# Smaller decay ring with a late group of states, double-buffered dt, state 0's output product moved to the vector engine, and an earlier hand-over of the transposed normalised input

A Trainium2 kernel in raw Bass, reviewed for correctness before it was run.

## The reference

~~~python
import numpy as np
import jax
import jax.numpy as jnp
def _softmax(x, axis=-1):
    return jax.nn.softmax(x, axis=axis)
def _gelu(x):
    return jax.nn.gelu(x, approximate=True)
def _silu(x):
    return jax.nn.silu(x)
def _sigmoid(x):
    return jax.nn.sigmoid(x)
def _layernorm(x, axis=-1, eps=1e-05):
    m = jnp.mean(x, axis=axis, keepdims=True)
    v = jnp.var(x, axis=axis, keepdims=True)
    return (x - m) / jnp.sqrt(v + eps)
def _scatter_add(tgt, idx, src, axis=0):
    return tgt.at[idx].add(src)
def _segment_sum(src, seg, n):
    return jax.ops.segment_sum(src, seg, n)
kernel_name = 'mk_macaron_d1_jaxref_r8_e6e42c'
def setup_inputs(seed: int=0):
    np.random.seed(seed)
    _w = jnp.asarray
    def _L0_attn_setup():
        import jax, jax.numpy as jnp
        import numpy as np
        H = 128
        D_IN = 256
        N = 16
        K = 4
        R = 128
        EPS = 1e-06
        def _rmsnorm(x, w):
            var = jnp.mean(jnp.square(x), axis=-1, keepdims=True)
            return x * jax.lax.rsqrt(var + EPS) * w
        def _selective_scan(x, dt, Bm, Cm, A_log, D_param):
            A = -jnp.exp(A_log)
            def step(h, inp):
                dt_t, B_t, C_t, x_t = inp
                dA = jnp.exp(dt_t[..., None] * A[None])
                h = dA * h + (dt_t * x_t)[..., None] * B_t[:, None, :]
                y = jnp.einsum('bdn,bn->bd', h, C_t)
                return (h, y)
            B_, L_, d = x.shape
            h0 = jnp.zeros((B_, d, A.shape[1]), jnp.float32)
            xs = (dt.swapaxes(0, 1), Bm.swapaxes(0, 1), Cm.swapaxes(0, 1), x.swapaxes(0, 1))
            _, ys = jax.lax.scan(step, h0, xs)
            return ys.swapaxes(0, 1) + D_param * x
        key = jax.random.key(seed)
        ks = jax.random.split(key, 12)
        B, L = (2, 256)
        s = lambda *sh: 1.0 / np.sqrt(sh[-1])
        inp = {'x': jax.random.normal(ks[0], (B, L, H), jnp.float32), 'norm_w': jnp.ones((H,), jnp.float32), 'in_proj_w': jax.random.normal(ks[1], (2 * D_IN, H), jnp.float32) * s(H), 'conv_w': jax.random.normal(ks[2], (D_IN, 1, K), jnp.float32) * s(K), 'conv_b': jnp.zeros((D_IN,), jnp.float32), 'x_proj_w': jax.random.normal(ks[3], (R + 2 * N, D_IN), jnp.float32) * s(D_IN), 'dt_proj_w': jax.random.normal(ks[4], (D_IN, R), jnp.float32) * D_IN ** (-0.5), 'dt_proj_b': jax.random.uniform(ks[5], (D_IN,), jnp.float32, 0.001, 0.1), 'A_log': jnp.log(jnp.broadcast_to(jnp.arange(1, N + 1, dtype=jnp.float32), (D_IN, N))), 'D_param': jnp.ones((D_IN,), jnp.float32), 'out_proj_w': jax.random.normal(ks[6], (H, D_IN), jnp.float32) * s(D_IN)}
        return inp
    _L0_attn_in = _L0_attn_setup()
    def _L0_ffn_setup():
        import jax, jax.numpy as jnp
        import numpy as np
        H = 128
        I = 128
        E = 8
        key = jax.random.key(seed)
        ks = jax.random.split(key, 8)
        s = 0.02
        x = jax.random.normal(ks[0], (4, 256, H), dtype=jnp.float32)
        Wg = jax.random.normal(ks[1], (H, E), dtype=jnp.float32) * s
        bg = jnp.zeros((E,), dtype=jnp.float32)
        W1 = jax.random.normal(ks[2], (E, H, I), dtype=jnp.float32) * s
        b1 = jnp.zeros((E, I), dtype=jnp.float32)
        W2 = jax.random.normal(ks[3], (E, I, H), dtype=jnp.float32) * s
        b2 = jnp.zeros((E, H), dtype=jnp.float32)
        return {'x': x, 'Wg': Wg, 'bg': bg, 'W1': W1, 'b1': b1, 'W2': W2, 'b2': b2}
    _L0_ffn_in = _L0_ffn_setup()
    _d = {'L0_attn_x': _L0_attn_in['x'], 'L0_attn_norm_w': _L0_attn_in['norm_w'], 'L0_attn_in_proj_w': _L0_attn_in['in_proj_w'], 'L0_attn_conv_w': _L0_attn_in['conv_w'], 'L0_attn_conv_b': _L0_attn_in['conv_b'], 'L0_attn_x_proj_w': _L0_attn_in['x_proj_w'], 'L0_attn_dt_proj_w': _L0_attn_in['dt_proj_w'], 'L0_attn_dt_proj_b': _L0_attn_in['dt_proj_b'], 'L0_attn_A_log': _L0_attn_in['A_log'], 'L0_attn_D_param': _L0_attn_in['D_param'], 'L0_attn_out_proj_w': _L0_attn_in['out_proj_w'], 'L0_ffn_Wg': _L0_ffn_in['Wg'], 'L0_ffn_bg': _L0_ffn_in['bg'], 'L0_ffn_W1': _L0_ffn_in['W1'], 'L0_ffn_b1': _L0_ffn_in['b1'], 'L0_ffn_W2': _L0_ffn_in['W2'], 'L0_ffn_b2': _L0_ffn_in['b2']}
    _x0 = _d['L0_attn_x']
    _d['L0_attn_x'] = jax.random.normal(jax.random.fold_in(jax.random.key(seed), 1), (32, 256, 128), dtype=_x0.dtype)
    del _x0
    return _d
def reference(L0_attn_x, L0_attn_norm_w, L0_attn_in_proj_w, L0_attn_conv_w, L0_attn_conv_b, L0_attn_x_proj_w, L0_attn_dt_proj_w, L0_attn_dt_proj_b, L0_attn_A_log, L0_attn_D_param, L0_attn_out_proj_w, L0_ffn_Wg, L0_ffn_bg, L0_ffn_W1, L0_ffn_b1, L0_ffn_W2, L0_ffn_b2):
    def _L0_attn_ref(x, norm_w, in_proj_w, conv_w, conv_b, x_proj_w, dt_proj_w, dt_proj_b, A_log, D_param, out_proj_w):
        import jax, jax.numpy as jnp
        import numpy as np
        H = 128
        D_IN = 256
        N = 16
        K = 4
        R = 128
        EPS = 1e-06
        def _rmsnorm(x, w):
            var = jnp.mean(jnp.square(x), axis=-1, keepdims=True)
            return x * jax.lax.rsqrt(var + EPS) * w
        def _selective_scan(x, dt, Bm, Cm, A_log, D_param):
            A = -jnp.exp(A_log)
            def step(h, inp):
                dt_t, B_t, C_t, x_t = inp
                dA = jnp.exp(dt_t[..., None] * A[None])
                h = dA * h + (dt_t * x_t)[..., None] * B_t[:, None, :]
                y = jnp.einsum('bdn,bn->bd', h, C_t)
                return (h, y)
            B_, L_, d = x.shape
            h0 = jnp.zeros((B_, d, A.shape[1]), jnp.float32)
            xs = (dt.swapaxes(0, 1), Bm.swapaxes(0, 1), Cm.swapaxes(0, 1), x.swapaxes(0, 1))
            _, ys = jax.lax.scan(step, h0, xs)
            return ys.swapaxes(0, 1) + D_param * x
        residual = x
        xn = _rmsnorm(x, norm_w)
        xz = xn @ in_proj_w.T
        x_path, z_path = jnp.split(xz, 2, axis=-1)
        xc = x_path.swapaxes(1, 2)
        xc = jax.lax.conv_general_dilated(xc, conv_w, window_strides=(1,), padding=[(K - 1, 0)], feature_group_count=D_IN, dimension_numbers=('NCH', 'OIH', 'NCH'))
        xc = xc + conv_b[None, :, None]
        x_path = jax.nn.silu(xc.swapaxes(1, 2))
        x_dbl = x_path @ x_proj_w.T
        dt_x, Bm, Cm = (x_dbl[..., :R], x_dbl[..., R:R + N], x_dbl[..., R + N:])
        dt = jax.nn.softplus(dt_x @ dt_proj_w.T + dt_proj_b)
        y = _selective_scan(x_path.astype(jnp.float32), dt.astype(jnp.float32), Bm.astype(jnp.float32), Cm.astype(jnp.float32), A_log.astype(jnp.float32), D_param.astype(jnp.float32))
        y = y.astype(x.dtype) * jax.nn.silu(z_path)
        return y @ out_proj_w.T + residual
    def _L0_ffn_ref(x, Wg, bg, W1, b1, W2, b2):
        import jax, jax.numpy as jnp
        import numpy as np
        H = 128
        I = 128
        E = 8
        B, S, Hd = x.shape
        xf = x.reshape(-1, Hd)
        logits = xf @ Wg + bg
        gates = jax.nn.softmax(logits, axis=-1)
        idx = jnp.argmax(gates, axis=-1)
        h = jax.nn.gelu(jnp.einsum('th,ehi->tei', xf, W1) + b1, approximate=False)
        y = jnp.einsum('tei,eih->teh', h, W2) + b2
        out = jnp.take_along_axis(y, idx[:, None, None], axis=1)[:, 0, :]
        return out.reshape(B, S, Hd)
    x = L0_attn_x
    x = x + 0.5 * _L0_ffn_ref(_layernorm(x, axis=-1), L0_ffn_Wg, L0_ffn_bg, L0_ffn_W1, L0_ffn_b1, L0_ffn_W2, L0_ffn_b2)
    x = x + _L0_attn_ref(_layernorm(x, axis=-1), L0_attn_norm_w, L0_attn_in_proj_w, L0_attn_conv_w, L0_attn_conv_b, L0_attn_x_proj_w, L0_attn_dt_proj_w, L0_attn_dt_proj_b, L0_attn_A_log, L0_attn_D_param, L0_attn_out_proj_w)
    x = x + 0.5 * _L0_ffn_ref(_layernorm(x, axis=-1), L0_ffn_Wg, L0_ffn_bg, L0_ffn_W1, L0_ffn_b1, L0_ffn_W2, L0_ffn_b2)
    return x
_drawn_inputs = setup_inputs
def setup_inputs(seed=0):
    import zlib
    import numpy as np
    out = dict(_drawn_inputs(seed))
    spreads = {'L0_attn_norm_w': (1.0, 0.2),
     'L0_attn_conv_b': (0.0, 0.1),
     'L0_attn_D_param': (1.0, 0.2),
     'L0_ffn_bg': (0.0, 0.1),
     'L0_ffn_b1': (0.0, 0.8),
     'L0_ffn_b2': (0.0, 0.1)}
    factors = {'L0_attn_dt_proj_b': 8.0, 'L0_ffn_W1': 2.864}
    for name, (base, spread) in spreads.items():
        noise = np.random.default_rng([zlib.crc32(name.encode()), seed]).standard_normal(out[name].shape)
        drawn = base * np.exp(spread * noise) if base else spread * noise
        out[name] = jnp.asarray(drawn.astype(out[name].dtype))
    for name, factor in factors.items():
        out[name] = (out[name] * factor).astype(out[name].dtype)
    return out
~~~

## The kernel before

This version passed the check below.

Parts that the change does not touch are left out, as marked.

~~~python
from contextlib import ExitStack
import concourse.bass as bass
import numpy as np
from concourse import mybir
F32 = mybir.dt.float32
BF16 = mybir.dt.bfloat16
ALU = mybir.AluOpType
ACT = mybir.ActivationFunctionType
AX_X = mybir.AxisListType.X
P = 128
H = 128
L = 256
NTOK = 32 * L
CH = 2 * L
NB = CH // L
J = CH // P
NCH = NTOK // CH
DI = 256
HF = DI // P
N = 16
SLOTS = N
K = 4
R = 128
E = 8
BIG = 1.0e30
XR = 8
HR = 8
LN_EPS, RMS_EPS = 1e-5, 1e-6
FIRST, LAST = -3, NCH + 1
LOOP0, LOOP1 = 3, NCH - 3
G_SEQ = [("oh_f1", 1, 2), ("oh_f2", 0, -2), ("x1", 1, 1), ("x0", 0, 1), ("z0", 0, 1), ("z1", 1, 1),
         ("dtx", 0, 1), ("out", 1, -1), ("y_f1", 0, 2), ("bc", 1, 1), ("dt0", 0, 1), ("dt1", 0, 1),
         ("ln_f1", 1, 3), ("gate_f1", 1, 3), ("y_f2", 0, -2), ("ln_f2", 1, -1), ("gate_f2", 1, -1),
         ("ln_p", 0, 2)]
G_AT = {name: (bank, off) for name, bank, off in G_SEQ}
UNITS = [0, 1, 2, 2, 1, 2, 1, 2, 1, 1, 2, 1, 0, 0, 0, 0]
assert sum(UNITS) == 2 * E
POOL_C = (0, 2, 4, 6, 8, 10, 12, 14)
Q = 4
FRONT = {0: 3, 1: -1}
EXPERT = {0: 2, 1: -2}
def g_uses(i, name):
    bank = G_AT[name][0]
    n = sum(0 <= k + off < NCH for k in range(FIRST, i) for _, b, off in G_SEQ if b == bank)
    for other, b, off in G_SEQ:
        if other == name:
            return n
        n += b == bank and 0 <= i + off < NCH
G_EACH = [sum(b == bank for _, b, _ in G_SEQ) for bank in range(2)]
class Iteration:
    def __init__(self, i0, turn=None):
        self.i0, self.turn = i0, turn
    def value(self, at_i0, each):
        return at_i0 if self.turn is None else at_i0 + 2 * each * self.turn
    def has(self, off):
        return 0 <= self.i0 + off < NCH
    def wait(self, eng, sem, off, each, k):
        n = each * (self.i0 + off) + k
        if n > 0:
            eng.wait_ge(sem, self.value(n, each))
    def wait_full(self, eng, g_full, name):
        bank = G_AT[name][0]
        eng.wait_ge(g_full[bank], self.value(g_uses(self.i0, name) + 1, G_EACH[bank]))
    def wait_read(self, eng, g_free, name):
        bank = G_AT[name][0]
        eng.wait_ge(g_free[bank], self.value(g_uses(self.i0, name) + 1, G_EACH[bank]))
    def wait_free(self, eng, g_free, name):
        bank, n = G_AT[name][0], g_uses(self.i0, name)
        if n > 0:
            eng.wait_ge(g_free[bank], self.value(n, G_EACH[bank]))
    def before(self):
        return Iteration(self.i0 - 1, self.turn)
    def tiles(self, off, j=0, n=J):
        return bass.ds(self.value(J * (self.i0 + off) + j, J) % (J * XR), n)
def schedule(eng, body):
    for i in range(FIRST, LOOP0):
# ... lines 77 to 84 left out
NP, NV = on_pool(N), N - on_pool(N)
# ... lines 86 to 88 left out
def macaron_kernel(nc, x, winT, wxT, wdtT, woT, norm_w, conv_w, conv_b, dt_b, a_log, d_param,
                   wg, bg, w1, b1, w2, b2, ident, rank, pick, diag, block, out):
    with ExitStack() as ctx:
        def sb(name, shape, dt=F32):
            return ctx.enter_context(nc.sbuf_tensor(name, shape, dt))
        def psum(name, shape):
            return ctx.enter_context(nc.psum_tensor(name, shape, F32))
        def sem(name):
            return ctx.enter_context(nc.semaphore(name))
        X = sb("X", [P, XR * J, H])
# ... lines 99 to 107 left out
        A = sb("A", [P, HF, N])
        D = sb("D", [P, HF])
# ... lines 110 to 128 left out
        xn = sb("xn", [P, 2, J, H])
        xnT = sb("xnT", [P, 2, CH])
        lg = sb("lg", [P, 2, J, E])
        eq = sb("eq", [P, 2, J, E])
        mx = sb("mx", [P, 2, 2, J])
        oh = sb("oh", [P, 2, J, 3, E], BF16)
        ohT = sb("ohT", [3 * E, 2, CH], BF16)
        hs = sb("hs", [P, 2, CH])
        yT = sb("yT", [P, CH])
        xrT = yT
        xp = sb("xp", [P, HF, NB, K - 1 + L])
        xs = sb("xs", [P, 2, HF, NB, L])
        zs = sb("zs", [P, 2, HF, CH])
        T3 = sb("T3", [3 * 2 * N, 2, CH], BF16)
        sp = sb("sp", [P, HF, CH])
        dt = sb("dt", [P, HF, NB, L])
        dtx = sb("dtx", [P, 2, HF, CH])
        dA = sb("dA", [P, N, HF, NB, L])
        hb = sb("hb", [P, HR, HF, CH])
        pair = sb("pair", [P, 3, HF, CH])
        cs = sb("cs", [P, 2, CH])
        y2 = sb("y2", [P, HF, CH])
        set_buf = [hb[0:3 * E, k].rearrange("p h t -> p (h t)") for k in range(3)]
        Diag = set_buf[0].rearrange("p (e i) -> p e i", e=E)
        Block = set_buf[1].rearrange("p (e i) -> p e i", e=E)
        b_raw = set_buf[2][:, 0:2 * P].rearrange("p (n i) -> p n i", n=2)
        b_rest = set_buf[2][:, 2 * P:4 * P].rearrange("p (n i) -> p n i", n=2)
        xr = sp[:, 0, :].rearrange("p (j h) -> p j h", j=J)
        xn_p = sp[:, 1, :].rearrange("p (j h) -> p j h", j=J)
        dxs = y2[:, 0, :]
        t_rest = y2[0:3 * 2 * N, 1, :]
        G = [psum(f"G{b}", [P, CH]) for b in range(2)]
        PH = psum("PH", [P, CH])
        PY = psum("PY", [P, CH])
        PB = psum("PB", [P, CH])
        PC = psum("PC", [P, CH])
        Y = psum("Y", [P, HF, CH])
# ... lines 166 to 172 left out
        x_out = sem("x_out")
        g_full = [sem(f"g{b}_full") for b in range(2)]
        g_free = [sem(f"g{b}_free") for b in range(2)]
        names = ["f1", "f2", "p"]
        stats = [sem(f"stats_{w}") for w in names]
# ... lines 178 to 220 left out
        N_ZERO = 7
        N_SET = 9
# ... lines 223 to 243 left out
        def _(pe):
            pe.wait_ge(set_up, N_SET)
            pe.wait_ge(weights_in, 16 * len(loads))
            def transposes(it, name, src):
                b = G_AT[name][0]
                it.wait_free(pe, g_free, name)
                for j in range(J):
                    last = nc.tensor.transpose(G[b][:, P * j:P * (j + 1)], src(j), Id[:, :])
                last.then_inc(g_full[b], 1)
            def product(it, name, rows, terms, wait=True):
                b = G_AT[name][0]
                it.wait_free(pe, g_free, name)
                for k, (lhsT, rhs) in enumerate(terms):
                    last = nc.tensor.matmul(G[b][0:rows, :], lhsT, rhs, start=k == 0, stop=k == len(terms) - 1)
                last.then_inc(g_full[b], 1)
            def first_product(it, w, e):
                off = EXPERT[w]
                if e == 0:
                    it.wait_read(pe, g_free, f"oh_f{w + 1}")
                    if w == 1 and it.has(EXPERT[0]):
                        it.wait(pe, gelu[0], EXPERT[0], E, E)
                else:
                    it.wait(pe, gelu[w], off, E, e)
# ... lines 267 to 282 left out
            def y_transposes(it, w):
                it.wait(pe, y_copied[w], EXPERT[w], 1, 1)
                transposes(it, f"y_f{w + 1}", lambda j: yT[:, P * j:P * (j + 1)])
            def broadcast_b(it, off, n):
# ... lines 287 to 289 left out
                it.wait(pe, bx, off, N, n)
                nc.tensor.matmul(PB[:, :], Pick[:, n:n + 1].broadcast_to([3 * 2 * N, P]), T3[:, c, :], start=True, stop=True).then_inc(b_full, 1)
            def broadcast_c(it, n):
                if (n - 1) % N in POOL_C:
                    it.wait(pe, c_copied, 0, NP, on_pool(n))
                else:
                    it.wait(pe, prod, 0, NV, n - on_pool(n))
                nc.tensor.matmul(PC[:, :], Pick[:, N + n:N + n + 1].broadcast_to([3 * 2 * N, P]), T3[:, it.i0 % 2, :], start=True, stop=True) \
                    .then_inc(c_full, 1)
            def sum_states(it, off, q):
# ... lines 300 to 306 left out
                for h in range(HF):
                    last = nc.tensor.matmul(Y[:, h, :], Id[:, :], pair[:, q % 2, h, :],
                                            start=False, stop=q == N // Q - 1)
                last.then_inc(summed, 1)
            def body(it):
                waiting = []
                def next_unit(units):
                    if units:
                        w, e = units.pop(0)
                        if it.has(EXPERT[w]):
                            first_product(it, w, e)
                            waiting.append((w, e))
                            if len(waiting) > 1:
                                second_product(it, *waiting.pop(0))
                    elif waiting and (not slot_units(s) or waiting[0] == (0, E - 1) and not it.has(EXPERT[1])):
                        second_product(it, *waiting.pop(0))
                for s in range(SLOTS):
# ... lines 324 to 326 left out
                    for w in range(2):
                        if s == 0 and it.has(EXPERT[w]):
                            name = f"oh_f{w + 1}"
                            b = G_AT[name][0]
                            it.wait(pe, gate[w], EXPERT[w], 5, 5)
                            it.wait_free(pe, g_free, name)
                            for j in range(J):
                                last = nc.tensor.transpose(Gb[b][0:3 * E, P * j:P * (j + 1)],
                                                           oh[:, w, j].rearrange("p r e -> p (r e)"), Idb[:, :])
                            last.then_inc(g_full[b], 1)
                    c = (it.i0 + 1) % 2
                    xsc = xs[:, c].rearrange("p h b l -> p h (b l)")
                    next_unit(units)
                    if s == 1 and it.has(1):
                        it.before().wait_read(pe, g_free, "ln_p")
                        product(it, "x1", P, [(Win[:, P:2 * P], xrT[:, :])])
                    if s == 3 and it.has(1):
# ... lines 344 to 356 left out
                    if s == 1 and it.has(1):
                        product(it, "x0", P, [(Win[:, 0:P], xrT[:, :])])
                    if s == 3 and it.has(1):
                        product(it, "z1", P, [(Win[:, 3 * P:4 * P], xrT[:, :])])
                    if s == 6 and it.has(-1):
                        it.wait(pe, gated, -1, 1, 1)
                        it.wait_free(pe, g_free, "out")
                        for j in range(J):
                            for h in range(HF):
                                last = nc.tensor.matmul(G[1][:, P * j:P * (j + 1)], y2[:, h, P * j:P * (j + 1)],
                                                        Wo[:, h, :], start=h == 0, stop=h == HF - 1)
                        last.then_inc(g_full[1], 1)
                    if s == 7 and it.has(2):
                        y_transposes(it, 0)
                    if s == 8 and it.has(1):
                        product(it, "bc", 3 * 2 * N, [(Wbc[:, h, :], xsc[:, h, :]) for h in range(HF)])
                    if s in (9, 10) and it.has(1):
                        h = s - 9
                        it.wait_read(pe, g_free, "dtx")
                        product(it, f"dt{h}", P, [(Wdt[:, P * h:P * (h + 1)], dxs[:, :])])
                    if s == 12 and it.has(-2):
                        y_transposes(it, 1)
                    for w in range(2):
                        if s == (10, 13)[w] and it.has(FRONT[w]):
                            it.wait(pe, normed[w], FRONT[w], 1, 1)
                            transposes(it, f"ln_f{w + 1}", lambda j: xn[:, w, j, :])
                        if s == (12, 14)[w] and it.has(FRONT[w]):
                            name = f"gate_f{w + 1}"
                            b = G_AT[name][0]
                            it.wait_read(pe, g_free, f"ln_f{w + 1}")
                            for j in range(J):
                                last = nc.tensor.matmul(G[b][:, E * j:E * (j + 1)], xnT[:, w, P * j:P * (j + 1)],
                                                        Wg[:, :], start=True, stop=True)
                            last.then_inc(g_full[b], 1)
                    if s == 15 and it.has(2):
                        it.wait(pe, rms_normed, 2, 1, 1)
                        transposes(it, "ln_p", lambda j: xr[:, j, :])
            schedule(pe, body)
        @blk.scalar
        def _(act):
            act.wait_ge(weights_in, 16 * len(loads))
            nc.scalar.activation(A[:, :, :], A[:, :, :], ACT.Exp).then_inc(a_exp, 1)
            act.wait_ge(set_up, N_SET)
            act.wait_ge(zeroed, N_ZERO)
            def copy_out(it, name, dst, rows=P):
                b = G_AT[name][0]
                it.wait_full(act, g_full, name)
                nc.scalar.copy(dst, G[b][0:rows, :]).then_inc(g_free[b], 1)
            def y_copy(it, w):
                off = EXPERT[w]
                it.wait(act, w2_done[w], off, E, E)
                if w == 1 and it.has(2):
                    it.wait_full(act, g_full, "y_f1")
                if w == 0 and it.has(-3):
                    it.before().wait_full(act, g_full, "y_f2")
                if w == 1 and not it.has(2) and it.has(-3):
                    it.before().wait_full(act, g_full, "y_f2")
                if w == 0 and not it.has(-3) and it.has(1):
                    it.before().wait_full(act, g_full, "y_f1")
                nc.scalar.copy(yT[:, :], PY[:, :]).then_inc(y_copied[w], 1)
            def decays(it, states):
                for n in states:
                    it.wait(act, scan, 0, N, n + 1)
                    for h in range(HF):
                        nc.scalar.activation(dA[:, n, h, :, 1:L], dt[:, h, :, 1:L], ACT.Exp,
                                             scale=A[:, h, n:n + 1]).then_inc(decay, 1)
            def body(it):
                c = (it.i0 + 1) % 2
                for s in range(SLOTS):
                    if s in POOL_C and it.has(0):
                        k = on_pool(s)
                        it.wait(act, c_full, 0, N, s + 1)
                        it.wait(act, prod_p, 0, NP, k - 1)
                        nc.scalar.copy(cs[:, k % 2, :], PC[:, :]).then_inc(c_copied, 1)
                    for w, e in slot_units(s):
                        if it.has(EXPERT[w]):
                            if e >= 2:
                                it.wait(act, w2_done[w], EXPERT[w], E, e - 1)
                            it.wait(act, pre_act[w], EXPERT[w], E, e + 1)
                            nc.scalar.activation(hs[:, e % 2, :], PH[:, :], ACT.Gelu).then_inc(gelu[w], 1)
                            if w == 1 and e == 1 and it.has(EXPERT[0]):
                                y_copy(it, 0)
                    if s == 7 and it.has(EXPERT[0]) and not it.has(EXPERT[1]):
                        y_copy(it, 0)
                    if s == 0 and it.has(1):
                        before = it.before()
                        before.wait_full(act, g_full, "ln_p")
                        nc.scalar.copy(xrT[:, :], G[0][:, :]).then_inc(g_free[0], 1)
                    if s == 2 and it.has(1):
                        it.wait(act, conv, 1, 2 * (K - 1), 0)
                        for h in (1, 0):
                            it.wait_full(act, g_full, f"x{h}")
                            src = G[h][:, :].rearrange("p (b l) -> p b l", b=NB)
                            nc.scalar.copy(xp[:, h, :, K - 1:K - 1 + L], src)
                            nc.scalar.activation(xs[:, c, h], src, ACT.Identity, scale=Wc[:, h, K - 1:K],
                                                 bias=Bc[:, h:h + 1]).then_inc(g_free[h], 1)
                    if s == 5 and it.has(1):
                        it.wait(act, gated, -1, 1, 1)
                        for h in range(HF):
                            it.wait_full(act, g_full, f"z{h}")
                            nc.scalar.activation(zs[:, c, h, :], G[h][:, :], ACT.Silu).then_inc(g_free[h], 1)
                        it.wait(act, conv, 1, 2 * (K - 1), 2 * (K - 1))
                        nc.scalar.activation(xs[:, c], xs[:, c], ACT.Silu).then_inc(silu_x, 1)
                    if s == 7 and it.has(1):
                        if it.has(-1):
                            it.wait_full(act, g_full, "out")
                        copy_out(it, "dtx", dxs[:, :])
                    if s == 9 and it.has(1):
                        it.wait(act, prod, -1, NV, NV)
                        it.wait_full(act, g_full, "bc")
                        nc.scalar.copy(T3[:, c, :], G[1][0:3 * 2 * N, :]).then_inc(t_part, 1)
                    if s == 11 and it.has(1):
                        it.wait_read(act, g_free, "bc")
                        nc.scalar.copy(T3[0:2 * 2 * N, c, :], t_rest[0:2 * 2 * N, :]).then_inc(t_part, 1)
                    if s in (9, 10) and it.has(1):
                        h = s - 9
                        if h == 0:
                            it.wait(act, residual, 1, 1, 1)
                            it.wait(act, decay, 0, HF * N, HF * N)
                        it.wait_full(act, g_full, f"dt{h}")
                        nc.scalar.activation(dt[:, h].rearrange("p b l -> p (b l)"), G[0][:, :], ACT.Relu,
                                             bias=Bdt[:, h:h + 1]).then_inc(relu, 1)
                        nc.scalar.activation(sp[:, h, :], G[0][:, :], ACT.Abs, bias=Bdt[:, h:h + 1]) \
                            .then_inc(g_free[0], 1)
                    if s == 11 and it.has(FRONT[0]):
                        copy_out(it, "ln_f1", xnT[:, 0, :])
                    if s == 12 and it.has(EXPERT[1]):
                        y_copy(it, 1)
                    if s == 12 and it.has(1):
                        it.wait_read(act, g_free, "dt1")
                        nc.scalar.activation(sp[:, :, :], sp[:, :, :], ACT.Exp, scale=-1.0).then_inc(soft, 1)
                        it.wait(act, soft, 1, 2, 1)
                        nc.scalar.activation(sp[:, :, :], sp[:, :, :], ACT.Ln, bias=1.0).then_inc(soft, 1)
                    if s == 13 and it.has(FRONT[1]):
                        copy_out(it, "ln_f2", xnT[:, 1, :])
                    if s == 13 and it.has(1):
                        it.wait(act, dt_ready, 1, 1, 1)
                    if it.has(1) and s >= 13:
                        decays(it, {13: range(0, 5), 14: range(5, 10), 15: range(10, N)}[s])
            schedule(act, body)
        @blk.vector
        def _(dve):
            nc.vector.memset(dA[:, :, :, :, 0:1], 0.0).then_inc(zeroed, 1)
            nc.vector.memset(xp[:, :, :, 0:K - 1], 0.0).then_inc(zeroed, 1)
            nc.vector.memset(half[:, :], -0.5).then_inc(zeroed, 1)
            nc.vector.memset(eps[:, 0], LN_EPS).then_inc(zeroed, 1)
            nc.vector.memset(eps[:, 1], RMS_EPS).then_inc(zeroed, 1)
            nc.vector.memset(ticket[:, 0:1], 0.0).then_inc(zeroed, 1)
            dve.wait_ge(weights_in, 16 * len(loads))
            nc.vector.tensor_copy(Idb[:, :], Id[:, :]).then_inc(zeroed, 1)
            dve.wait_ge(a_exp, 1)
            nc.vector.tensor_scalar(A[:, :, :], A[:, :, :], -1.0, None, ALU.mult).then_inc(set_up, 1)
            nc.vector.tensor_scalar(Win[:, :], Win[:, :], Wn[:, 0:1], None, ALU.mult).then_inc(set_up, 1)
            nc.vector.tensor_copy(b_part[:, :, :], b_raw[:, :, :]).then_inc(set_up, 1)
            for h in range(HF):
                last = nc.vector.tensor_scalar(Dd[:, h, :], Id[:, :], D[:, h:h + 1], None, ALU.mult)
            last.then_inc(set_up, 1)
            dve.wait_ge(set_up, 4)
            nc.vector.tensor_tensor(b_rest[0:2 * E], b_raw[0:2 * E], b_part[0:2 * E], ALU.subtract).then_inc(set_up, 1)
# ... lines 516 to 520 left out
            nc.vector.tensor_tensor(Diag[:, :, :], Diag[:, :, :],
                                    b_part[:, 0:1, :].broadcast_to([3 * E, E, P]), ALU.mult).then_inc(set_up, 1)
            dve.wait_ge(set_up, 8)
            nc.vector.tensor_tensor(Lm[:, :, :], Diag[:, :, :], Block[:, :, :], ALU.add).then_inc(set_up, 1)
            dve.wait_ge(set_up, N_SET)
            dve.wait_ge(zeroed, N_ZERO)
            def norm_stats(it, w, off):
# ... lines 528 to 530 left out
                for j in range(J):
                    last = nc.vector.bn_stats(stat[:, w, j, :], X[:, it.tiles(off, j, 1), :])
                last.then_inc(stats[w], 1)
                it.wait(dve, stats[w], off, 1, 1)
                it.wait(dve, scale_ready[w], off, 1, 0)
                nc.vector.tensor_copy(ticket[:, 1:2], ticket[:, 0:1])
                for j in range(J):
                    last = nc.vector.bn_aggr(mv[:, w, j, :], stat[:, w, j, :])
                last.then_inc(moments[w], 1)
            def normalize(it, w, off, dst, scale, done):
                for j in range(J):
                    last = nc.vector.tensor_scalar(dst[:, j:j + 1, :], X[:, it.tiles(off, j, 1), :],
                                                   mv[:, w, j, 0:1], scale[:, j:j + 1], ALU.subtract, ALU.mult)
                last.then_inc(done, 1)
            def state_bx(it, off, n):
                c = (it.i0 + off) % 2
                if n == 0:
                    it.wait(dve, dtx_ready, off, 1, 1)
                it.wait(dve, b_full, off, N, n + 1)
                it.wait(dve, paired, off, N // 2, (n - HR) // 2 + 1)
                nc.vector.tensor_tensor(hb[:, n % HR], dtx[:, c], PB[:, None, :].broadcast_to([P, HF, CH]),
                                        ALU.mult).then_inc(bx, 1)
            def state_scan(it, n):
                it.wait(dve, decay, 0, HF * N, HF * (n + 1))
                it.wait(dve, bx, 0, N, n + 1)
                h = hb[:, n % HR].rearrange("p h t -> p (h t)")
                nc.vector.tensor_tensor_scan(h, dA[:, n].rearrange("p h b l -> p (h b l)"), h, 0.0,
                                             ALU.mult, ALU.add).then_inc(scan, 1)
            def state_prod(it, n):
                if n in POOL_C:
                    return
                it.wait(dve, c_full, 0, N, n + 1)
                it.wait(dve, scan, 0, N, n + 1)
                nc.vector.tensor_tensor(hb[:, n % HR], hb[:, n % HR], PC[:, None, :].broadcast_to([P, HF, CH]),
                                        ALU.mult).then_inc(prod, 1)
            def convolve(it, k):
                c = (it.i0 + 1) % 2
                for h in (1, 0):
                    if k == 0:
                        it.wait_read(dve, g_free, f"x{h}")
                    else:
                        it.wait(dve, conv, 1, 2 * (K - 1), 2 * k - h)
                    nc.vector.scalar_tensor_tensor(xs[:, c, h], xp[:, h, :, k:k + L], Wc[:, h, k:k + 1],
                                                   xs[:, c, h], ALU.mult, ALU.add).then_inc(conv, 1)
            def one_hot(it, w):
                off, name = FRONT[w], f"gate_f{w + 1}"
                b = G_AT[name][0]
                it.wait_full(dve, g_full, name)
                nc.vector.tensor_tensor(lg[:, w].rearrange("p j e -> p (j e)"), G[b][:, 0:J * E], Bg[:, :],
                                        ALU.add).then_inc(g_free[b], 1)
                it.wait_read(dve, g_free, name)
                nc.vector.tensor_reduce(mx[:, w, 0], lg[:, w], AX_X, ALU.max).then_inc(gate[w], 1)
                it.wait(dve, gate[w], off, 5, 1)
                nc.vector.tensor_tensor(eq[:, w], lg[:, w], mx[:, w, 0, :, None].broadcast_to([P, J, E]),
                                        ALU.is_ge).then_inc(gate[w], 1)
                it.wait(dve, gate[w], off, 5, 2)
                nc.vector.tensor_tensor(eq[:, w], eq[:, w], Rank[:, :].rearrange("p (j e) -> p j e", j=J),
                                        ALU.mult).then_inc(gate[w], 1)
                it.wait(dve, gate[w], off, 5, 3)
                nc.vector.tensor_reduce(mx[:, w, 1], eq[:, w], AX_X, ALU.max).then_inc(gate[w], 1)
                it.wait(dve, gate[w], off, 5, 4)
                nc.vector.tensor_tensor(oh[:, w], eq[:, w, :, None, :].broadcast_to([P, J, 3, E]),
                                        mx[:, w, 1, :, None, None].broadcast_to([P, J, 3, E]),
                                        ALU.is_equal).then_inc(gate[w], 1)
            def one_hot_out(it, w):
                name = f"oh_f{w + 1}"
                b = G_AT[name][0]
                it.wait_full(dve, g_full, name)
                nc.vector.tensor_copy(ohT[:, w, :], Gb[b][0:3 * E, 0:CH]).then_inc(g_free[b], 1)
            def add_to_x(it, name, off, scale):
                b = G_AT[name][0]
                it.wait_full(dve, g_full, name)
                xc = X[:, it.tiles(off), :]
                nc.vector.scalar_tensor_tensor(xc, G[b][:, :].rearrange("p (j h) -> p j h", j=J), scale, xc,
                                               ALU.mult, ALU.add).then_inc(g_free[b], 1)
            def body(it):
                for s in range(SLOTS):
# ... lines 608 to 615 left out
                    if s == 3 and it.has(-1):
                        it.wait(dve, summed, -1, N // Q, N // Q)
                        nc.vector.tensor_tensor(y2[:, :, :], Y[:, :, :], zs[:, (it.i0 - 1) % 2], ALU.mult) \
                            .then_inc(gated, 1)
                    if s in (3, 4) and it.has(1):
# ... lines 621 to 632 left out
                    if s == 9 and it.has(-1):
                        dve.wait_ge(set_up, N_SET)
                        it.wait_read(dve, g_free, "out")
                        norm_stats(it, 1, -1)
                    if s == 10 and it.has(1):
                        c = (it.i0 + 1) % 2
                        it.wait(dve, t_part, 1, 2, 1)
                        nc.vector.tensor_tensor(t_rest[:, :], G[1][0:3 * 2 * N, :], T3[:, c, :],
                                                ALU.subtract).then_inc(g_free[1], 1)
                    if s == 11 and it.has(2):
                        dve.wait_ge(set_up, N_SET)
                        it.wait_read(dve, g_free, "y_f1")
                        norm_stats(it, 2, 2)
                    if s == 11 and it.has(-1):
                        it.wait(dve, scale_ready[1], -1, 1, 1)
                        normalize(it, 1, -1, xn[:, 1], rstd[:, 1], normed[1])
                    if s == 12 and it.has(1):
                        c = (it.i0 + 1) % 2
                        it.wait(dve, t_part, 1, 2, 2)
                        nc.vector.tensor_tensor(T3[0:2 * N, c, :], t_rest[0:2 * N, :], T3[0:2 * N, c, :],
                                                ALU.subtract).then_inc(t_ready, 1)
                    if s == 13 and it.has(-2):
                        add_to_x(it, "y_f2", -2, 0.5)
                    if s == 14 and it.has(-2):
                        it.wait_read(dve, g_free, "y_f2")
                        dve.sem_inc(x_final, 1)
                    if s == 13 and it.has(FRONT[0]):
                        one_hot(it, 0)
                    if s == 14 and it.has(2):
                        it.wait(dve, scale_ready[2], 2, 1, 1)
                        it.wait(dve, dt_ready, 1, 1, 1)
                        normalize(it, 2, 2, xr, rms[:, 1], rms_normed)
                        normalize(it, 2, 2, xn_p, rstd[:, 2], normed[2])
                    if s == N - 1:
                        if it.has(FRONT[1]):
                            one_hot(it, 1)
                        if it.has(1):
                            state_bx(it, 1, 0)
            schedule(dve, body)
        @blk.gpsimd
        def _(pool):
            pool.wait_ge(zeroed, N_ZERO)
            def inverse_root(it, w, off):
                m = 5 if w == 2 else 1
                it.wait(pool, moments[w], off, 1, 1)
                nc.gpsimd.tensor_tensor(vt[:, w, :], mv[:, w, :, 1], eps[:, 0], ALU.add).then_inc(pool_ln[w], 1)
                it.wait(pool, pool_ln[w], off, m, 1)
                it.wait(pool, normed[w], off, 1, 0)
                last = nc.gpsimd.tensor_tensor(rstd[:, w, :], vt[:, w, :], half[:, 0:J], ALU.pow)
                if w < 2:
                    last.then_inc(scale_ready[w], 1)
                    return
                last.then_inc(pool_ln[w], 1)
                it.wait(pool, pool_ln[w], off, m, 2)
                nc.gpsimd.tensor_tensor(vt[:, w, :], rstd[:, w, :], rstd[:, w, :], ALU.mult).then_inc(pool_ln[w], 1)
                it.wait(pool, pool_ln[w], off, m, 3)
                nc.gpsimd.tensor_tensor(vt[:, w, :], vt[:, w, :], mv[:, w, :, 1], ALU.mult).then_inc(pool_ln[w], 1)
                it.wait(pool, pool_ln[w], off, m, 4)
                nc.gpsimd.tensor_tensor(vt[:, w, :], vt[:, w, :], eps[:, 1], ALU.add).then_inc(pool_ln[w], 1)
                it.wait(pool, pool_ln[w], off, m, 5)
                nc.gpsimd.tensor_tensor(rms[:, 0], vt[:, w, :], half[:, 0:J], ALU.pow).then_inc(rms_root, 1)
                it.wait(pool, rms_root, off, 1, 1)
                nc.gpsimd.tensor_tensor(rms[:, 1], rms[:, 0], rstd[:, w, :], ALU.mult).then_inc(scale_ready[w], 1)
            def product_c(it, n):
                k = on_pool(n)
                it.wait(pool, scan, 0, N, n + 1)
                it.wait(pool, c_copied, 0, NP, k + 1)
                nc.gpsimd.tensor_tensor(hb[:, n % HR], hb[:, n % HR], cs[:, k % 2, None, :].broadcast_to([P, HF, CH]),
                                        ALU.mult).then_inc(prod_p, 1)
            def add_pair(it, off, q):
                dst = 2 if q % 2 else q // 2 % 2
                it.wait(pool, prod, off, NV, 2 * q + 2 - on_pool(2 * q + 2))
                it.wait(pool, prod_p, off, NP, on_pool(2 * q + 2))
                if q % 2 == 0:
                    it.wait(pool, summed, off, N // Q, q // 2 - 1)
                a = 2 * q % HR
                nc.gpsimd.tensor_tensor(pair[:, dst], hb[:, a], hb[:, a + 1], ALU.add).then_inc(paired, 1)
            def add_four(it, off, q):
                it.wait(pool, paired, off, N // 2, 2 * q + 2)
                nc.gpsimd.tensor_tensor(pair[:, q % 2], pair[:, q % 2], pair[:, 2], ALU.add).then_inc(added, 1)
            def body(it):
                c = (it.i0 + 1) % 2
                for s in range(SLOTS):
                    if s == 0 and it.has(-1):
                        add_pair(it, -1, N // 2 - 1)
                        add_four(it, -1, N // Q - 1)
                    if s == 0 and it.has(1):
                        it.wait(pool, normed[2], 1, 1, 1)
                        xc = X[:, it.tiles(1), :]
                        nc.gpsimd.tensor_tensor(xc, xc, xn_p, ALU.add).then_inc(residual, 1)
                    if s % 2 == 0 and s > 0 and it.has(0):
                        add_pair(it, 0, s // 2 - 1)
                        if s % Q == 0:
                            add_four(it, 0, s // Q - 1)
                    if s in POOL_C and it.has(0):
                        product_c(it, s)
                    if s == 6 and it.has(3):
                        inverse_root(it, 0, 3)
                    if s == 10 and it.has(-1):
                        inverse_root(it, 1, -1)
                    if s == 12 and it.has(2):
                        inverse_root(it, 2, 2)
                    if s == 12 and it.has(1):
                        it.wait(pool, soft, 1, 2, 2)
                        d = dt[:, :, :, :].rearrange("p h b l -> p h (b l)")
                        nc.gpsimd.tensor_tensor(d, d, sp[:, :, :], ALU.add).then_inc(dt_ready, 1)
                    if s == 13 and it.has(1):
                        it.wait(pool, dt_ready, 1, 1, 1)
                        it.wait(pool, bx, -1, N, N)
                        nc.gpsimd.tensor_tensor(dtx[:, c], d, xs[:, c].rearrange("p h b l -> p h (b l)"),
                                                ALU.mult).then_inc(dtx_ready, 1)
            rms_root = ctx.enter_context(nc.semaphore("rms_root"))
            schedule(pool, body)
def kernel(**inputs):
    import concourse.bacc as _bacc
    import ml_dtypes as _ml
    from concourse.bass_utils import run_bass_kernel_spmd as _run
# ... lines 750 to 754 left out
    rank = np.tile(np.arange(E, 0, -1, dtype=np.float32), (P, J))
# ... lines 756 to 764 left out
    arrays = {
# ... lines 766 to 772 left out
        "wg": flat(v["L0_ffn_Wg"]), "bg": flat(np.tile(v["L0_ffn_bg"], (P, J))),
# ... lines 774 to 780 left out
    args = [nc.dram_tensor(f"in_{k}", a.shape, mybir.dt.from_np(a.dtype), kind="ExternalInput").ap()
            for k, a in arrays.items()]
    out = nc.dram_tensor("out_0", (NTOK, H), F32, kind="ExternalOutput").ap()
# ... lines 784 to 787 left out
~~~

## The change

The decay factors `dA` shrink from 16 slots to `DR = 12`. States 12 to 15 reuse slots 4 to 7 and are computed in slot 11 of their own iteration, from a `dt` that is now double-buffered. This spreads the scalar engine's exponentials over the iteration. State 0's product with C moves from GpSimd to the vector engine, the expert units are re-spaced, and the `ln_p` normalise, transpose and copy into `xrT` finish at the end of the preceding iteration, so that the input projections can start at once.

~~~diff
--- before.py
+++ after.py
@@ -32,11 +32,14 @@
          ("dtx", 0, 1), ("out", 1, -1), ("y_f1", 0, 2), ("bc", 1, 1), ("dt0", 0, 1), ("dt1", 0, 1),
          ("ln_f1", 1, 3), ("gate_f1", 1, 3), ("y_f2", 0, -2), ("ln_f2", 1, -1), ("gate_f2", 1, -1),
          ("ln_p", 0, 2)]
 G_AT = {name: (bank, off) for name, bank, off in G_SEQ}
-UNITS = [0, 1, 2, 2, 1, 2, 1, 2, 1, 1, 2, 1, 0, 0, 0, 0]
+UNITS = [0, 1, 2, 1, 2, 2, 1, 2, 2, 1, 2, 0, 0, 0, 0, 0]
 assert sum(UNITS) == 2 * E
-POOL_C = (0, 2, 4, 6, 8, 10, 12, 14)
+POOL_C = (2, 4, 6, 8, 10, 12, 14)
+DR = 12
+DECAYS = [0, 1, 2, 3, 8, 9, 10, 11, 4, 5, 6, 7, 12, 13, 14, 15]
+DA_AT = [n if n < DR else n - 8 for n in range(N)]
 Q = 4
 FRONT = {0: 3, 1: -1}
 EXPERT = {0: 2, 1: -2}
 def g_uses(i, name):
@@ -140,11 +143,11 @@
         xs = sb("xs", [P, 2, HF, NB, L])
         zs = sb("zs", [P, 2, HF, CH])
         T3 = sb("T3", [3 * 2 * N, 2, CH], BF16)
         sp = sb("sp", [P, HF, CH])
-        dt = sb("dt", [P, HF, NB, L])
+        dt = sb("dt", [P, 2, HF, NB, L])
         dtx = sb("dtx", [P, 2, HF, CH])
-        dA = sb("dA", [P, N, HF, NB, L])
+        dA = sb("dA", [P, DR, HF, NB, L])
         hb = sb("hb", [P, HR, HF, CH])
         pair = sb("pair", [P, 3, HF, CH])
         cs = sb("cs", [P, 2, CH])
         y2 = sb("y2", [P, HF, CH])
@@ -387,9 +390,9 @@
                             for j in range(J):
                                 last = nc.tensor.matmul(G[b][:, E * j:E * (j + 1)], xnT[:, w, P * j:P * (j + 1)],
                                                         Wg[:, :], start=True, stop=True)
                             last.then_inc(g_full[b], 1)
-                    if s == 15 and it.has(2):
+                    if s == 14 and it.has(2):
                         it.wait(pe, rms_normed, 2, 1, 1)
                         transposes(it, "ln_p", lambda j: xr[:, j, :])
             schedule(pe, body)
         @blk.scalar
@@ -413,22 +416,23 @@
                     it.before().wait_full(act, g_full, "y_f2")
                 if w == 0 and not it.has(-3) and it.has(1):
                     it.before().wait_full(act, g_full, "y_f1")
                 nc.scalar.copy(yT[:, :], PY[:, :]).then_inc(y_copied[w], 1)
-            def decays(it, states):
+            def decays(it, off, states):
                 for n in states:
-                    it.wait(act, scan, 0, N, n + 1)
+                    last = n - 8 if n >= DR else max(m for m in range(N) if DA_AT[m] == n)
+                    it.wait(act, scan, 0, N, last + 1)
                     for h in range(HF):
-                        nc.scalar.activation(dA[:, n, h, :, 1:L], dt[:, h, :, 1:L], ACT.Exp,
+                        nc.scalar.activation(dA[:, DA_AT[n], h, :, 1:L], dt[:, (it.i0 + off) % 2, h, :, 1:L], ACT.Exp,
                                              scale=A[:, h, n:n + 1]).then_inc(decay, 1)
             def body(it):
                 c = (it.i0 + 1) % 2
                 for s in range(SLOTS):
                     if s in POOL_C and it.has(0):
                         k = on_pool(s)
                         it.wait(act, c_full, 0, N, s + 1)
                         it.wait(act, prod_p, 0, NP, k - 1)
-                        nc.scalar.copy(cs[:, k % 2, :], PC[:, :]).then_inc(c_copied, 1)
+                        nc.scalar.copy(cs[:, (NP * it.i0 + k) % 2, :], PC[:, :]).then_inc(c_copied, 1)
                     for w, e in slot_units(s):
                         if it.has(EXPERT[w]):
                             if e >= 2:
                                 it.wait(act, w2_done[w], EXPERT[w], E, e - 1)
@@ -437,12 +441,8 @@
                             if w == 1 and e == 1 and it.has(EXPERT[0]):
                                 y_copy(it, 0)
                     if s == 7 and it.has(EXPERT[0]) and not it.has(EXPERT[1]):
                         y_copy(it, 0)
-                    if s == 0 and it.has(1):
-                        before = it.before()
-                        before.wait_full(act, g_full, "ln_p")
-                        nc.scalar.copy(xrT[:, :], G[0][:, :]).then_inc(g_free[0], 1)
                     if s == 2 and it.has(1):
                         it.wait(act, conv, 1, 2 * (K - 1), 0)
                         for h in (1, 0):
                             it.wait_full(act, g_full, f"x{h}")
@@ -471,18 +471,19 @@
                     if s in (9, 10) and it.has(1):
                         h = s - 9
                         if h == 0:
                             it.wait(act, residual, 1, 1, 1)
-                            it.wait(act, decay, 0, HF * N, HF * N)
                         it.wait_full(act, g_full, f"dt{h}")
-                        nc.scalar.activation(dt[:, h].rearrange("p b l -> p (b l)"), G[0][:, :], ACT.Relu,
+                        nc.scalar.activation(dt[:, c, h].rearrange("p b l -> p (b l)"), G[0][:, :], ACT.Relu,
                                              bias=Bdt[:, h:h + 1]).then_inc(relu, 1)
                         nc.scalar.activation(sp[:, h, :], G[0][:, :], ACT.Abs, bias=Bdt[:, h:h + 1]) \
                             .then_inc(g_free[0], 1)
                     if s == 11 and it.has(FRONT[0]):
                         copy_out(it, "ln_f1", xnT[:, 0, :])
-                    if s == 12 and it.has(EXPERT[1]):
+                    if s == 11 and it.has(EXPERT[1]):
                         y_copy(it, 1)
+                    if s == 11 and it.has(0):
+                        decays(it, 0, DECAYS[DR:])
                     if s == 12 and it.has(1):
                         it.wait_read(act, g_free, "dt1")
                         nc.scalar.activation(sp[:, :, :], sp[:, :, :], ACT.Exp, scale=-1.0).then_inc(soft, 1)
                         it.wait(act, soft, 1, 2, 1)
@@ -491,9 +492,12 @@
                         copy_out(it, "ln_f2", xnT[:, 1, :])
                     if s == 13 and it.has(1):
                         it.wait(act, dt_ready, 1, 1, 1)
                     if it.has(1) and s >= 13:
-                        decays(it, {13: range(0, 5), 14: range(5, 10), 15: range(10, N)}[s])
+                        decays(it, 1, DECAYS[:DR][4 * (s - 13):4 * (s - 12)])
+                    if s == 14 and it.has(2):
+                        it.wait_full(act, g_full, "ln_p")
+                        nc.scalar.copy(xrT[:, :], G[0][:, :]).then_inc(g_free[0], 1)
             schedule(act, body)
         @blk.vector
         def _(dve):
             nc.vector.memset(dA[:, :, :, :, 0:1], 0.0).then_inc(zeroed, 1)
@@ -550,12 +554,12 @@
                 it.wait(dve, paired, off, N // 2, (n - HR) // 2 + 1)
                 nc.vector.tensor_tensor(hb[:, n % HR], dtx[:, c], PB[:, None, :].broadcast_to([P, HF, CH]),
                                         ALU.mult).then_inc(bx, 1)
             def state_scan(it, n):
-                it.wait(dve, decay, 0, HF * N, HF * (n + 1))
+                it.wait(dve, decay, 0, HF * N, HF * (DECAYS.index(n) + 1))
                 it.wait(dve, bx, 0, N, n + 1)
                 h = hb[:, n % HR].rearrange("p h t -> p (h t)")
-                nc.vector.tensor_tensor_scan(h, dA[:, n].rearrange("p h b l -> p (h b l)"), h, 0.0,
+                nc.vector.tensor_tensor_scan(h, dA[:, DA_AT[n]].rearrange("p h b l -> p (h b l)"), h, 0.0,
                                              ALU.mult, ALU.add).then_inc(scan, 1)
             def state_prod(it, n):
                 if n in POOL_C:
                     return
@@ -657,9 +661,9 @@
                         it.wait_read(dve, g_free, "y_f2")
                         dve.sem_inc(x_final, 1)
                     if s == 13 and it.has(FRONT[0]):
                         one_hot(it, 0)
-                    if s == 14 and it.has(2):
+                    if s == 13 and it.has(2):
                         it.wait(dve, scale_ready[2], 2, 1, 1)
                         it.wait(dve, dt_ready, 1, 1, 1)
                         normalize(it, 2, 2, xr, rms[:, 1], rms_normed)
                         normalize(it, 2, 2, xn_p, rstd[:, 2], normed[2])
@@ -696,9 +700,9 @@
             def product_c(it, n):
                 k = on_pool(n)
                 it.wait(pool, scan, 0, N, n + 1)
                 it.wait(pool, c_copied, 0, NP, k + 1)
-                nc.gpsimd.tensor_tensor(hb[:, n % HR], hb[:, n % HR], cs[:, k % 2, None, :].broadcast_to([P, HF, CH]),
+                nc.gpsimd.tensor_tensor(hb[:, n % HR], hb[:, n % HR], cs[:, (NP * it.i0 + k) % 2, None, :].broadcast_to([P, HF, CH]),
                                         ALU.mult).then_inc(prod_p, 1)
             def add_pair(it, off, q):
                 dst = 2 if q % 2 else q // 2 % 2
                 it.wait(pool, prod, off, NV, 2 * q + 2 - on_pool(2 * q + 2))
@@ -733,9 +737,9 @@
                     if s == 12 and it.has(2):
                         inverse_root(it, 2, 2)
                     if s == 12 and it.has(1):
                         it.wait(pool, soft, 1, 2, 2)
-                        d = dt[:, :, :, :].rearrange("p h b l -> p h (b l)")
+                        d = dt[:, c].rearrange("p h b l -> p h (b l)")
                         nc.gpsimd.tensor_tensor(d, d, sp[:, :, :], ALU.add).then_inc(dt_ready, 1)
                     if s == 13 and it.has(1):
                         it.wait(pool, dt_ready, 1, 1, 1)
                         it.wait(pool, bx, -1, N, N)
~~~

## The check

The check is the build for the chip, then a run in the instruction-level simulator with its race detector on. The run must end, and the outputs must be finite and agree with the reference within bounds. The ways it can end:

A. it passes
B. a data race: two accesses to the same memory (SBUF, PSUM or DRAM) that nothing orders, a PSUM bank conflict among them
C. a semaphore race: a wait that different increments can meet, or an increment or clear that is not ordered with a wait and can change what the wait sees
D. deadlock or hang: instructions wait on each other for ever, whether the build finds the cycle, the simulator stops, or the run times out
E. NaN or inf turns up in an output or on the way
F. wrong values: finite, but they differ from the reference by more than the check allows
G. a read of memory that was never written or still holds another tile's data, or an access out of bounds
H. the build refuses the kernel: no space, an operand or instruction that the hardware rules do not allow, or a check of the builder such as low-precision accumulation
I. the chip stops the program with an error

## The review, before the run

**`dA` ring.** `DA_AT` sends states 12..15 to slots 4..7.
- The late writes (scalar, s == 11) wait for `last = n - 8`, that is scans 5..8 of the same chunk. Those are the readers of states 4..7.
- The next chunk's states 4..7 wait for `max(m ... DA_AT[m] == n)`, that is 12..15, so scans 13..16. Slots 0..3 and 8..11 wait for their own scan.
- Column 0 is zeroed over all 12 slots and never overwritten, since writers use `1:L`.

**`decay` counts.** Each chunk gives 24 increments in slots 13–15 of the iteration before and 8 in slot 11 of its own. The next chunk's increments begin at slot 13, so the order is exactly `DECAYS`. The scan waits for `HF * (DECAYS.index(n) + 1)`: state 4 needs 18, state 8 needs 10, state 12 needs 26, state 15 needs 32. All are right, at 32 per chunk.

**`dt` halves.** The writer uses `c = (i0+1)%2`, GpSimd uses `dt[:, c]`, and decays use `(it.i0 + off) % 2`. These agree. The wait on `decay` before the Relu is gone, and program order alone would be weak proof.
- The old readers are the decays of chunk it-1. Slot 15 of iteration it-1 waits for scan 16 of that chunk, and that scan waited for the last decay.
- GpSimd's `dtx` read is ordered through `dtx_ready`, `bx` and `scan`. So the write two iterations later is ordered.

**`cs` with `NP = 7`.** The global index is g = 7·i0 + k, and both sides use g % 2. The copy waits for `prod_p` ≥ g − 1, so product g − 2 has finished. The product waits for `c_copied` ≥ g + 1. A loop turn adds 14, which keeps the parity.

**`PC` and `hb` for state 0.**
- `broadcast_c(1)` now waits for `prod` ≥ 9·i0 + 1, and `broadcast_c(0)` for 9·i0, which covers state 15.
- `add_pair(q)` needs 2q+2−q = q+2 vector products and q GpSimd products. For q = 0 that is states 0 and 1. For q = 7 it is 9 and 7.
- The `T3` overwrite still waits for all NV products, and state 15 is the last of them.

**`xrT`, which is `yT`.** The copy now runs at scalar s == 14.
- It waits for `ln_p` full. Bank 0 runs …, `y_f1`, `dt0`, `dt1`, `y_f2`, `ln_p`, so both readers of `yT` have finished by then.
- `x0`, `x1`, `z0` and `z1` read it in the next iteration. The scalar engine waits for them at s == 2 and s == 5, before `y_copy(it, 0)` at s == 7. Unit (1,1) is number 9 and stays in slot 7 under the new `UNITS`, whose sum is 16.
- At i = −2 and i = 14 `has(2)` agrees with the old `has(1)` one iteration later.

**`xr` and `xn_p`, which are `sp`.** The normalise at s == 13 still waits for `dt_ready`, after GpSimd read `sp`. The next Abs writes wait for `residual`, and the scalar engine has by then seen `ln_p` full.

**Deadlock.**
- Scalar s == 11 `y_copy(it, 1)` needs the second product of unit 15. Its first product is in slot 10, and slot 11 is empty, so `next_unit` flushes it. Before it `gelu` of slot 10 is enough.
- Vector s == 13 waits for `dt_ready`, from GpSimd s == 12, from `soft` at scalar s == 12. That needs scan 12 and `broadcast_c(12)`, which are earlier. `one_hot(0)` frees `gate_f1` before the normalise blocks.
- PE s == 14 then has `rms_normed`, the freed `y_f2` and the `ln_f2` copy of s == 13. Scalar s == 14 makes its `PC` copy before it waits for `ln_p`.
- Slots 4 and 8 now hold two units each. The scalar engine does nothing after its units there, so PE work between them cannot wait on it.

**PSUM.** Banks G0 and G1 keep the `G_SEQ` order, and each use waits for the preceding free. That is the bank-wise guard the Trainium skill's "PSUM — Partial Sum Buffer" page asks for.

**Space and numerics.** `dA` gives back 16 KiB per partition and `dt` takes 4 KiB. The arithmetic is unchanged.

**Least trusted.** `xrT` over `yT` across the iteration boundary, and the lines not shown (`on_pool`, the middle of the PE slot). `on_pool` must count members of `POOL_C`, as its uses suggest.

A 85%, B 5%, C 1%, D 5%, E 0.5%, F 2%, G 0.5%, H 0.5%, I 0.5%

Forecast: A

## The result

The version passed the check.

## An earlier try

An earlier version of this change failed with a data race:

~~~text
RaceCondition: Single-core race (core 0)
WRITE(cs) without proper synchronization with prior op READ(cs) which is Pool instruction #57, but this WRITE is only synchronized with Pool instructions through #55.
Prior Instruction I-6452 :  PL TensorTensor wait:S[c_copied]>=7 out=[dt.float32@hb_set+6144:[[8192, 128], [1, 1024]]] in=[dt.float32@hb_set+6144:[[8192, 128], [1, 1024]], dt.float32@cs_set:[[1024, 128], [0, 2], [1, 512]]] op=AluOpType.mult  update:S[prod_p]++1
Current Instruction I-2662 : ACT TensorCopy wait:S[prod_p]>=6 out=[dt.float32@cs_set:[[1024, 128], [1, 512]]] in=[dt.float32@PC_set:[[512, 128], [1, 512]]]  update:S[c_copied]++1
~~~

From that version to this one:

~~~diff
--- before.py
+++ after.py
@@ -425,19 +425,19 @@
                         nc.scalar.activation(dA[:, DA_AT[n], h, :, 1:L], dt[:, (it.i0 + off) % 2, h, :, 1:L], ACT.Exp,
                                              scale=A[:, h, n:n + 1]).then_inc(decay, 1)
             def body(it):
                 c = (it.i0 + 1) % 2
                 for s in range(SLOTS):
                     if s in POOL_C and it.has(0):
                         k = on_pool(s)
                         it.wait(act, c_full, 0, N, s + 1)
                         it.wait(act, prod_p, 0, NP, k - 1)
-                        nc.scalar.copy(cs[:, k % 2, :], PC[:, :]).then_inc(c_copied, 1)
+                        nc.scalar.copy(cs[:, (NP * it.i0 + k) % 2, :], PC[:, :]).then_inc(c_copied, 1)
                     for w, e in slot_units(s):
                         if it.has(EXPERT[w]):
                             if e >= 2:
                                 it.wait(act, w2_done[w], EXPERT[w], E, e - 1)
                             it.wait(act, pre_act[w], EXPERT[w], E, e + 1)
                             nc.scalar.activation(hs[:, e % 2, :], PH[:, :], ACT.Gelu).then_inc(gelu[w], 1)
                             if w == 1 and e == 1 and it.has(EXPERT[0]):
                                 y_copy(it, 0)
                     if s == 7 and it.has(EXPERT[0]) and not it.has(EXPERT[1]):
@@ -695,19 +695,19 @@
                 nc.gpsimd.tensor_tensor(vt[:, w, :], vt[:, w, :], eps[:, 1], ALU.add).then_inc(pool_ln[w], 1)
                 it.wait(pool, pool_ln[w], off, m, 5)
                 nc.gpsimd.tensor_tensor(rms[:, 0], vt[:, w, :], half[:, 0:J], ALU.pow).then_inc(rms_root, 1)
                 it.wait(pool, rms_root, off, 1, 1)
                 nc.gpsimd.tensor_tensor(rms[:, 1], rms[:, 0], rstd[:, w, :], ALU.mult).then_inc(scale_ready[w], 1)
             def product_c(it, n):
                 k = on_pool(n)
                 it.wait(pool, scan, 0, N, n + 1)
                 it.wait(pool, c_copied, 0, NP, k + 1)
-                nc.gpsimd.tensor_tensor(hb[:, n % HR], hb[:, n % HR], cs[:, k % 2, None, :].broadcast_to([P, HF, CH]),
+                nc.gpsimd.tensor_tensor(hb[:, n % HR], hb[:, n % HR], cs[:, (NP * it.i0 + k) % 2, None, :].broadcast_to([P, HF, CH]),
                                         ALU.mult).then_inc(prod_p, 1)
             def add_pair(it, off, q):
                 dst = 2 if q % 2 else q // 2 % 2
                 it.wait(pool, prod, off, NV, 2 * q + 2 - on_pool(2 * q + 2))
                 it.wait(pool, prod_p, off, NP, on_pool(2 * q + 2))
                 if q % 2 == 0:
                     it.wait(pool, summed, off, N // Q, q // 2 - 1)
                 a = 2 * q % HR
                 nc.gpsimd.tensor_tensor(pair[:, dst], hb[:, a], hb[:, a + 1], ALU.add).then_inc(paired, 1)
~~~

## Which parts matter

Each of these was run through the same check:

- the change without its part at lines 430 to 444 (from `nc.scalar.copy(cs[:, k % 2, :], PC[:, :]).then_inc(c_copied, 1)`) of the kernel before: failed with a data race ("RaceCondition: Single-core race (core 0) / WRITE(yT) without proper synchronization with prior op WRITE(yT) which is Activation instruction #13, but this WRITE is only synchronized with Activation instructions through #12. / Prior Instruction I-2447 : ACT TensorCopy wait:S[g0_full]>=2 out=[dt.float32@yT_set:[[512, 128], [1, 512]]] in=[dt.float32@G0_set:[[512, 128], [1, 512]]]  update:S[g0_free]++1")

## Why

**The `cs` ring.** `POOL_C` went from eight members to seven, so `NP` is now odd. Each copy waits with `it.wait(act, prod_p, 0, NP, k - 1)`, which means 7·i0 + k − 1 finished products. Call g = 7·i0 + k the running number of a copy. The wait guarantees that product g − 2 is done, so the buffer must be chosen by g % 2. Both sides now do that: `cs[:, (NP * it.i0 + k) % 2, :]` on the scalar engine and the same index in `product_c`. A loop turn covers two iterations and adds 14, so the parity built into the loop body stays true.

The earlier try decides this point. Its shown difference from the passing version is only these two indices. With `k % 2`, chunk 0's last product (k = 6, state 14) and chunk 1's first copy (k = 0) both use buffer 0. The copy's wait is 7 − 1 = 6, the printed `wait:S[prod_p]>=6`. The reader is the seventh product, with `wait:S[c_copied]>=7` and `hb_set+6144`, which is 6 · 1024, the ring slot of state 14. With eight members, `k % 2` equalled the running parity, so the old index was safe.

**`xrT`, which is `yT`.** The copy moved from slot 0 to slot 14 of the iteration before.
- Against earlier writes of `yT`: it waits for `ln_p` full. `ln_p` is last on bank 0, after `y_f1` and `y_f2`, and PE issues those transposes only after `y_copied`.
- Against the next write: the projections wait for `ln_p` to be read. The scalar engine waits for them at slots 2 and 5, before `y_copy(it, 0)` in slot 7.

The run without lines 430 to 444 shows that the old copy had to go. That version keeps the slot 0 copy and adds the slot 14 one. Counting bank 0 at i0 = −2, `y_f1` is use 1 and `ln_p` is use 2. The prior instruction, with `wait:S[g0_full]>=2`, is therefore the new slot 14 copy, and the write it collides with fits the old copy at slot 0 of i0 = −1. The old copy waits only for `ln_p` full, already reached, and that does not show its own engine's earlier write finished. The two copies together would also have incremented `g_free[0]` twice for one use. That run also restores `k % 2` on the scalar side alone, so it says nothing separate about `cs`.

**The `dA` ring.** States 12 to 15 reuse slots 4 to 7.
- `last = n - 8 if n >= DR` makes the late group wait for scans 5 to 8 of its own chunk. Waiting for `n + 1` instead would deadlock: state 12's decay would wait for state 12's scan, which waits for that decay (not run).
- The next chunk's states 4 to 7 wait for scans 13 to 16, the last readers of those slots.
- The scan counts by position: `HF * (DECAYS.index(n) + 1)`. State 4 needs 18; the old formula would ask for 10, a count that does not by itself show that slot 4 was written (not run).

**`dt`.** The wait on all decays before the Relu is gone, because the halves alternate. In the iteration before a half is overwritten, the slot 15 decays wait for scan 16 of the chunk that last used it. That scan waited for all 32 of that chunk's decays. GpSimd's read is ordered through `dtx_ready`, `bx` and `scan`.

**Not settled.** The `dA`, `dt`, `UNITS` and normalise changes were not run separately. What is said of them here and in the review rests on counting plus the final pass. `on_pool` and `slot_units` are not printed; their uses fit the counts above.

## On a chip

The simulator pass leaves open how close a chip's Exp, Ln, Gelu and Silu values come to the simulated ones. Whether the new spread of the decays saves any time is shown by nothing here.

## The review in hindsight

The forecast was right. The step that decided it was the `cs` paragraph: it noticed that `NP = 7`, numbered the copies g = 7·i0 + k, and showed that `prod_p` ≥ g − 1 means product g − 2 has finished, which is the previous user of buffer g % 2. The earlier try failed on this very count.

The `xrT` paragraph also held. It ordered the copy after the two earlier readers of `yT` through `y_f1`, `y_f2` and `ln_p`, and before the next write through the projections.

Its boundary check was right too: `has(2)` at i is the same test as `has(1)` at i + 1. With `NCH` = 16, `has(2)` holds from i = −2 to 13 and the old block ran from −1 to 14; at i = 14 both tests are false. The review did not say what a leftover slot 0 copy would do, which is the fault the partial run shows.

## What to carry to other kernels

When the number of uses per iteration of a two-deep buffer changes, check its parity: under a wait that lets the writer run one depth ahead by a running count, an index that restarts each iteration is covered by that wait only if that number is a multiple of the depth. Otherwise index by the same running count that the semaphore wait uses, on the writer and the reader alike, and check that one turn of a rolled loop adds a multiple of the depth. When a write moves across an iteration boundary, make sure that the old one is gone, because a second write to the same bytes, with neither a wait nor an explicit drain to show that the first has finished, is a race even on one engine (PE's matmuls and transposes, which complete in program order, apart).
